# A change to a kernel

A Trainium2 kernel in Tile for eight cores. Each change is traced through the code before it is run; then its result is given, and at the end why.

## The inputs

From the reference program:

~~~python
kernel_name = 'mk_sandwich_d1_jaxref_r4_343e3b'
_drawn_inputs = setup_float32
def setup_float32(seed: int=0):
    np.random.seed(seed)
    _w = jnp.asarray
    def _L0_attn_setup():
        import jax, jax.numpy as jnp
        import numpy as np
        H = 16
        G = 4
        THETA = 10000.0
        def _rope(x, cos, sin):
            x0 = x[..., ::2]
            x1 = x[..., 1::2]
            r0 = x0 * cos - x1 * sin
            r1 = x0 * sin + x1 * cos
            return jnp.stack([r0, r1], axis=-1).reshape(x.shape)
        key = jax.random.key(0)
        ks = jax.random.split(key, 5)
        B, S, D = (2, 512, 256)
        return {'x': jax.random.normal(ks[0], (B, S, D), jnp.float32), 'Wq': jax.random.normal(ks[1], (D, D), jnp.float32) * 0.02, 'Wk': jax.random.normal(ks[2], (D, D // G), jnp.float32) * 0.02, 'Wv': jax.random.normal(ks[3], (D, D // G), jnp.float32) * 0.02, 'Wo': jax.random.normal(ks[4], (D, D), jnp.float32) * 0.02}
    _L0_attn_in = _L0_attn_setup()
    def _L0_ffn_setup():
        import jax, jax.numpy as jnp
        import numpy as np
        THRESH_FACTOR = 0.7
        def ternary_quantize(w):
            delta = THRESH_FACTOR * jnp.mean(jnp.abs(w))
            return jnp.where(w > delta, 1.0, jnp.where(w < -delta, -1.0, 0.0)).astype(w.dtype)
        key = jax.random.key(0)
        k1, k2, k3 = jax.random.split(key, 3)
        B, S, D_IN, D_OUT = (8, 1024, 256, 256)
        inp = {'input': jax.random.normal(k1, (B, S, D_IN), dtype=jnp.float32), 'weight': jax.random.normal(k2, (D_OUT, D_IN), dtype=jnp.float32) * (1.0 / np.sqrt(D_IN)), 'alpha': jnp.ones((1,), dtype=jnp.float32), 'bias': jax.random.normal(k3, (D_OUT,), dtype=jnp.float32) * (1.0 / np.sqrt(D_IN))}
        return inp
    _L0_ffn_in = _L0_ffn_setup()
    _d = {'L0_attn_x': _L0_attn_in['x'], 'L0_attn_Wq': _L0_attn_in['Wq'], 'L0_attn_Wk': _L0_attn_in['Wk'], 'L0_attn_Wv': _L0_attn_in['Wv'], 'L0_attn_Wo': _L0_attn_in['Wo'], 'L0_ffn_weight': _L0_ffn_in['weight'], 'L0_ffn_alpha': _L0_ffn_in['alpha'], 'L0_ffn_bias': _L0_ffn_in['bias']}
    _x0 = _d['L0_attn_x']
    _d['L0_attn_x'] = jax.random.normal(jax.random.fold_in(jax.random.key(0), 1), (8, 1024, 256), dtype=_x0.dtype)
    del _x0
    return _d
def setup_float32(seed=0):
    import zlib
    import numpy as np
    out = dict(_drawn_inputs(seed))
    spreads = {}
    factors = {'L0_attn_Wq': 3.738, 'L0_attn_Wk': 3.697, 'L0_ffn_bias': 8.0}
    for name, (base, spread) in spreads.items():
        noise = np.random.default_rng([zlib.crc32(name.encode()), seed]).standard_normal(out[name].shape)
        drawn = base * np.exp(spread * noise) if base else spread * noise
        out[name] = jnp.asarray(drawn.astype(out[name].dtype))
    for name, factor in factors.items():
        out[name] = (out[name] * factor).astype(out[name].dtype)
    return out
def setup_inputs():
    return {k: jnp.asarray(v).astype(jnp.bfloat16) for k, v in setup_float32(0).items()}
~~~

## The kernel

This version passes the check below.

~~~python
import numpy as np
import ml_dtypes
from concourse import mybir
B, S, D = 8, 1024, 256
H, G, HKV, HD = 16, 4, 4, 16
NT = 8
CHUNKS = [(0, 2), (2, 6), (6, 7), (7, 8)]
LAG = 2
AF = mybir.ActivationFunctionType
ALU = mybir.AluOpType
AX = mybir.AxisListType
def input_shard_spec():
    return {"L0_attn_x": (("core_a", "core_b", "hbm"), None, None)}
def _tables():
    inv = (1.0 / np.power(np.float32(10000.0), np.arange(0, D, 2, dtype=np.float32) / np.float32(D))).astype(np.float32)
    tok = np.arange(S).reshape(128, NT).T.reshape(-1)
    ang = (tok.astype(np.float32)[:, None] * inv[None, :]).astype(np.float32).astype(np.float64)
    cos, sin = np.cos(ang), np.sin(ang)
    sign = np.where(np.arange(HD) % 2 == 0, -1.0, 1.0)
    q = np.zeros((128, HKV, S))
    for g in range(HKV):
        for hh in range(G):
            f = (g * G + hh) * (HD // 2) + np.arange(HD) // 2
            q[hh * 32:hh * 32 + 16, g] = cos[:, f].T
            q[hh * 32 + 16:hh * 32 + 32, g] = (sin[:, f] * sign[None, :]).T
    k = np.zeros((128, S))
    f = np.arange(HD) // 2
    for g in range(HKV):
        k[g * 16:g * 16 + 16] = cos[:, f].T
        k[64 + g * 16:64 + g * 16 + 16] = (sin[:, f] * sign[None, :]).T
    rep = np.zeros((128, HKV, 128))
    for g in range(HKV):
        for c in range(128):
            rep[g * 16 + c % 16, g, c] = 1.0
            rep[64 + g * 16 + c % 16, g, c] = 1.0
    bf = ml_dtypes.bfloat16
    return q.astype(bf), k.astype(bf), rep.astype(bf), np.eye(128).astype(bf)
def kernel(tc, ins, outs):
    nc = tc.nc
    bf, f32 = mybir.dt.bfloat16, mybir.dt.float32
    qtab_np, ktab_np, rep_np, id_np = _tables()
    qtab_d = nc.inline_tensor(qtab_np, name="qtab")
    ktab_d = nc.inline_tensor(ktab_np, name="ktab")
    rep_d = nc.inline_tensor(rep_np, name="rep")
    id_d = nc.inline_tensor(id_np, name="ident")
    x_d = ins["L0_attn_x"]
    out_d = outs[0]
    groups = [list(range(8))]
    ET = mybir.EngineType
    PE, DVE, ACT, POOL = ET.PE, ET.DVE, ET.Activation, ET.Pool
    import contextlib
    with contextlib.ExitStack() as es:
        cst = es.enter_context(tc.sbuf_pool(name="cst", bufs=1))
        wk = es.enter_context(tc.sbuf_pool(name="wk", bufs=4))
        pp = es.enter_context(tc.sbuf_pool(name="pp", bufs=7))
        sp = es.enter_context(tc.psum_pool(name="sp", bufs=2))
        avp = es.enter_context(tc.psum_pool(name="avp", bufs=1))
        mp = es.enter_context(tc.psum_pool(name="mp", bufs=1))
        x_sb = cst.tile([128, NT, D], bf, name="x_sb")
        xv = x_d[0].rearrange("(p t) d -> p t d", p=128)
        ident = cst.tile([128, 128], bf, name="ident")
        wk_raw = cst.tile([128, 2, 64], bf, name="wk_raw")
        wq_raw = cst.tile([128, 2, D], bf, name="wq_raw")
        ktab = cst.tile([128, S], bf, name="ktab_sb")
        rep = cst.tile([128, HKV, 128], bf, name="rep_sb")
        qtab = cst.tile([128, HKV, S], bf, name="qtab_sb")
        wv = cst.tile([128, 2, 64], bf, name="wv")
        wo = cst.tile([128, 2, D], bf, name="wo")
        fw = cst.tile([128, 2, D], bf, name="fw")
        bias = cst.tile([128, D], bf, name="bias")
        alpha = cst.tile([128, 1], bf, name="alpha")
        warm = cst.tile([128, 1], f32, name="warm")
        eps = cst.tile([128, 1], f32, name="eps")
        nc.vector.memset(eps[:], 1e-5)
        def wview(k):
            return ins[k][:, :].rearrange("(j p) n -> p j n", p=128)
        c0 = CHUNKS[0][1] * 128
        nc.scalar.dma_start(out=wk_raw[:], in_=wview("L0_attn_Wk"))
        nc.scalar.dma_start(out=wq_raw[:], in_=wview("L0_attn_Wq"))
        nc.scalar.activation(warm[:], eps[:], AF.Sqrt)
        nc.gpsimd.dma_start(out=ident[:], in_=id_d[:])
        nc.sync.dma_start(out=x_sb[:, 0:2], in_=xv[:, 0:2])
        nc.sync.dma_start(out=x_sb[:, 2:4], in_=xv[:, 2:4])
        nc.sync.dma_start(out=ktab[:], in_=ktab_d[:])
        nc.sync.dma_start(out=rep[:], in_=rep_d[:])
        nc.sync.dma_start(out=qtab[:, 0, 0:c0], in_=qtab_d[:, 0, 0:c0])
        nc.sync.dma_start(out=x_sb[:, 4:6], in_=xv[:, 4:6])
        nc.sync.dma_start(out=x_sb[:, 6:8], in_=xv[:, 6:8])
        nc.sync.dma_start(out=wv[:], in_=wview("L0_attn_Wv"))
        nc.sync.dma_start(out=qtab[:, 1:, 0:c0], in_=qtab_d[:, 1:, 0:c0])
        nc.sync.dma_start(out=qtab[:, :, c0:], in_=qtab_d[:, :, c0:])
        nc.sync.dma_start(out=wo[:], in_=wview("L0_attn_Wo"))
        nc.sync.dma_start(out=fw[:], in_=wview("L0_ffn_weight"))
        nc.sync.dma_start(out=bias[:], in_=ins["L0_ffn_bias"][None, :].to_broadcast([128, D]))
        nc.sync.dma_start(out=alpha[:], in_=ins["L0_ffn_alpha"][None, :].to_broadcast([128, 1]))
        nhalf = cst.tile([128, 8], f32, name="nhalf")
        nc.vector.memset(nhalf[:], -0.5)
        vext = cst.tile([128, NT, HKV, 17], bf, name="vext")
        nc.vector.memset(vext[:, :, :, 16:17], 1.0)
        onesm = cst.tile([128, 128], f32, name="onesm")
        nc.vector.memset(onesm[:], 0.7 / (D * D))
        wkk = cst.tile([128, 2, 2, 64], bf, name="wkk")
        wqq = [cst.tile([128, 2, G, 2, HD], bf, name=f"wqq{g}") for g in range(HKV)]
        def stack_k():
            nc.gpsimd.tensor_copy(wkk[:, :, 0], wk_raw[:])
            for e in range(2):
                nc.gpsimd.tensor_copy(wkk[:, :, 1].rearrange("p j (c e) -> p j c e", e=2)[:, :, :, e],
                                      wk_raw[:].rearrange("p j (c e) -> p j c e", e=2)[:, :, :, 1 - e])
        def stack_q(g):
            for j in range(2):
                wq_v = wq_raw[:, j, g * 64:(g + 1) * 64].rearrange("p (h c) -> p h c", c=HD)
                nc.gpsimd.tensor_copy(wqq[g][:, j, :, 0], wq_v)
                for e in range(2):
                    nc.gpsimd.tensor_copy(wqq[g][:, j, :, 1].rearrange("p h (c e) -> p h c e", e=2)[:, :, :, e],
                                          wq_v.rearrange("p h (c e) -> p h c e", e=2)[:, :, :, 1 - e])
        xnT = cst.tile([128, 2, S], bf, name="xnT")
        krep = cst.tile([128, HKV, S], bf, name="krep")
        qrot = cst.tile([128, HKV, S], bf, name="qrot")
        def bank(big, dt, shape):
            n = int(np.prod(shape))
            per = 512 if dt == f32 else 1024
            if big == 2:
                t = avp.tile([128, per], dt, name="av")
            elif big:
                t = sp.tile([128, 3 * per], dt, name="s_ps")
            else:
                t = mp.tile([128, per], dt, name="m_ps")
            v = t[:, 0:n]
            if len(shape) == 2:
                v = v.rearrange("p (a b) -> p a b", a=shape[0])
            if len(shape) == 3:
                v = v.rearrange("p (a b c) -> p a b c", a=shape[0], b=shape[1])
            return v
        sd0 = []
        def rstd_act(mv, n, nm):
            sd = wk.tile([128, n], f32, name=f"sd{nm}")
            nc.scalar.activation(sd[:], mv[:, :, 1], AF.Sqrt, bias=eps[:, 0:1])
            sd0.append(sd)
            r = wk.tile([128, n], f32, name=f"r{nm}")
            nc.vector.reciprocal(r[:], sd[:])
            return r
        def rstd_pool(mv, n, nm):
            ve = wk.tile([128, n], f32, name=f"ve{nm}")
            nc.gpsimd.tensor_scalar(ve[:], mv[:, :, 1], 1e-5, 1.0, ALU.add, ALU.mult)
            r = wk.tile([128, n], f32, name=f"rp{nm}")
            nc.gpsimd.tensor_tensor(r[:], ve[:], nhalf[:, 0:n], ALU.pow)
            return r
        def stats(srcs, nm):
            n = len(srcs)
            st = wk.tile([128, n, 6], f32, name=f"st_{nm}")
            mv = wk.tile([128, n, 2], f32, name=f"mv_{nm}")
            for i, s in enumerate(srcs):
                nc.vector.bn_stats(st[:, i], s)
            for i, s in enumerate(srcs):
                nc.vector.bn_aggr(mv[:, i], st[:, i])
            return mv
        def q_proj(g, t0, t1, big=False):
            n = (t1 - t0) * 128
            cs = slice(t0 * 128, t1 * 128)
            q_ps = bank(big, f32, [n])
            for j in range(2):
                nc.tensor.matmul(q_ps, lhsT=wqq[g][:, j].rearrange("p h a c -> p (h a c)"),
                                 rhs=xnT[:, j, cs], start=j == 0, stop=j == 1)
            nc.vector.tensor_tensor(qrot[:, g, cs], q_ps, qtab[:, g, cs], ALU.mult)
        kp = cst.tile([128, S], bf, name="kp")
        def k_rep(g, t0, t1, act, big):
            cs = slice(t0 * 128, t1 * 128)
            kr_ps = bank(big, f32, [(t1 - t0) * 128])
            nc.tensor.matmul(kr_ps, lhsT=rep[:, g], rhs=kp[:, cs], start=True, stop=True)
            if act:
                nc.scalar.copy(krep[:, g, cs], kr_ps)
            else:
                nc.vector.tensor_copy(krep[:, g, cs], kr_ps)
        def v_proj(t0, n):
            v_ps = bank(2, f32, [n, 64])
            for i in range(n):
                t = t0 + i
                for j in range(2):
                    nc.tensor.matmul(v_ps[:, i], lhsT=xnT[:, j, t * 128:(t + 1) * 128], rhs=wv[:, j], start=j == 0, stop=j == 1)
            nc.vector.tensor_copy(vext[:, t0:t0 + n, :, 0:16], v_ps.rearrange("p t (g c) -> p t g c", g=HKV))
        xc = cst.tile([128, NT, D], f32, name="xc")
        mvs = {}
        fr = {}
        FB = {0: 1, 2: 0, 4: 2, 6: 0}
        def f_stats(t0):
            mv = stats([x_sb[:, t0 + i] for i in range(2)], f"x{t0}")
            for i in range(2):
                mvs[t0 + i] = mv[:, i, 0:1]
            fr[t0] = rstd_act(mv, 2, f"x{t0}") if t0 == 0 else rstd_pool(mv, 2, f"x{t0}")
        def f_norm(t0):
            xT_ps = bank(FB[t0], bf, [2, 256])
            for i in range(2):
                t = t0 + i
                xn = wk.tile([128, D], bf, name="xn")
                nc.vector.tensor_scalar(xn[:], x_sb[:, t], mvs[t], fr[t0][:, i:i + 1], ALU.subtract, ALU.mult)
                for j in range(2):
                    nc.tensor.transpose(xT_ps[:, j, i * 128:(i + 1) * 128], xn[:, j * 128:(j + 1) * 128], ident[:])
            fr[t0] = xT_ps
        def f_copy(t0):
            nc.vector.tensor_copy(xnT[:, :, t0 * 128:(t0 + 2) * 128], fr[t0])
        def f_k(t0):
            cs = slice(t0 * 128, (t0 + 2) * 128)
            k_ps = bank(2 if t0 == 0 else FB[t0], f32, [256])
            for j in range(2):
                nc.tensor.matmul(k_ps, lhsT=wkk[:, j].rearrange("p a c -> p (a c)"), rhs=xnT[:, j, cs], start=j == 0, stop=j == 1)
            nc.vector.tensor_tensor(kp[:, cs], k_ps, ktab[:, cs], ALU.mult)
        woc = cst.tile([128, 2, D], bf, name="woc")
        wT = cst.tile([128, 2, D], bf, name="wT")
        bc = cst.tile([128, D], f32, name="bc")
        def centre(dst, src, nm):
            n = src.shape[1]
            sm = wk.tile([128, n], f32, name=f"sm{nm}")
            nc.vector.tensor_reduce(sm[:], src, axis=AX.X, op=ALU.add)
            nc.vector.tensor_scalar(sm[:], sm[:], 1.0 / D, None, ALU.mult)
            for j in range(n):
                nc.vector.tensor_scalar(dst[:, j], src[:, j], sm[:, j:j + 1], None, ALU.subtract)
        def ternary():
            rs = wk.tile([128, 1], f32, name="rs")
            nc.vector.tensor_reduce(rs[:], fw[:].rearrange("p a b -> p (a b)"), axis=AX.X, op=ALU.add, apply_absolute_value=True)
            d_ps = bank(False, f32, [1])
            nc.tensor.matmul(d_ps, lhsT=onesm[:], rhs=rs[:], start=True, stop=True)
            dl = wk.tile([128, 2], f32, name="dl")
            nc.vector.tensor_copy(dl[:, 0:1], d_ps)
            nc.vector.tensor_scalar(dl[:, 1:2], d_ps, -1.0, None, ALU.mult)
            al = wk.tile([128, 1], f32, name="al")
            nc.vector.tensor_copy(al[:], alpha[:])
            ta = wk.tile([128, 2, D], bf, name="ta")
            tb = wk.tile([128, 2, D], bf, name="tb")
            nc.vector.tensor_scalar(ta[:], fw[:], dl[:, 0:1], al[:, 0:1], ALU.is_gt, ALU.mult)
            nc.vector.tensor_scalar(tb[:], fw[:], dl[:, 1:2], al[:, 0:1], ALU.is_lt, ALU.mult)
            nc.vector.tensor_tensor(ta[:], ta[:], tb[:], ALU.subtract)
            w_ps = bank(False, bf, [2, D])
            for jo in range(2):
                for ji in range(2):
                    nc.tensor.transpose(w_ps[:, ji, jo * 128:(jo + 1) * 128], ta[:, jo, ji * 128:(ji + 1) * 128], ident[:])
            wt = wk.tile([128, 2, D], bf, name="wt")
            nc.vector.tensor_copy(wt[:], w_ps)
            centre(wT, wt[:], "t")
        res = cst.tile([128, NT, D], bf, name="res")
        on = cst.tile([128, NT, D], bf, name="on")
        items = []
        group_of = {}
        for ci, (t0, t1) in enumerate(CHUNKS):
            kpb = 4 // (t1 - t0)
            gps = [(0, 1), (2, 3)] if ci == 0 else [(g,) for g in range(HKV)]
            for gp in gps:
                for k0 in range(0, NT, kpb):
                    for g in gp:
                        for h in range(G):
                            items.append((ci, g, h, list(range(k0, k0 + kpb))))
                for g in gp:
                    group_of[ci, g] = gp
        batches = [items[i:i + 3] for i in range(0, len(items), 3)]
        live = {}
        def scores(b):
            its = batches[b]
            s_ps = sp.tile([128, 3, 512], f32, name="s_ps")
            for k in range(4):
                for i, (ci, g, h, ks) in enumerate(its):
                    t0, t1 = CHUNKS[ci]
                    n = (t1 - t0) * 128
                    if k < len(ks):
                        nc.tensor.matmul(s_ps[:, i, k * n:(k + 1) * n], lhsT=krep[32 * h:32 * h + 32, g, ks[k] * 128:(ks[k] + 1) * 128],
                                         rhs=qrot[32 * h:32 * h + 32, g, t0 * 128:t1 * 128], start=True, stop=True)
            live[b] = s_ps
        def expo(b):
            p_sb = pp.tile([128, 3, 512], bf, name="p_sb")
            m = len(batches[b])
            nc.scalar.activation(p_sb[:, 0:m], live[b][:, 0:m], AF.Exp, scale=1.0 / 16.0)
            live[b] = p_sb
        avs = {}
        def opens(b, i):
            ci, g, h, ks = batches[b][i]
            return h == 0 and ks[0] == 0 and g == group_of[ci, g][0]
        def av(b, i):
            ci, g, h, ks = batches[b][i]
            gp = group_of[ci, g]
            t0, t1 = CHUNKS[ci]
            nq = t1 - t0
            nh = G * len(gp)
            hh = (g - gp[0]) * G + h
            n = nq * 128
            if opens(b, i):
                avs[ci, gp] = avp.tile([128, 512], f32, name="av")
            avv = avs[ci, gp][:, 0:nq * nh * 17].rearrange("p (t h c) -> p t h c", t=nq, h=nh)
            for k, kt in enumerate(ks):
                for q in range(nq):
                    first = kt == 0 and hh == 0 and q == 0
                    last = kt == NT - 1 and hh == nh - 1 and q == nq - 1
                    nc.tensor.matmul(avv[:, q, hh], lhsT=live[b][:, i, k * n + q * 128:k * n + (q + 1) * 128], rhs=vext[:, kt, g],
                                     start=first, stop=last, skip_group_check=True)
            if last:
                rc = wk.tile([128, nq, nh, 1], f32, name=f"rc{nq}")
                nc.vector.reciprocal(rc[:], avv[:, :, :, 16:17])
                nc.vector.tensor_tensor(on[:, t0:t1, gp[0] * 64:(gp[-1] + 1) * 64].rearrange("p t (h c) -> p t h c", h=nh),
                                        avv[:, :, :, 0:16], rc[:].to_broadcast([128, nq, nh, 16]), ALU.mult)
        def post(t, n, big, part=None):
            rstd = rstd_act if big else rstd_pool
            st = {}
            ts = range(n)
            def s1():
                onT = wk.tile([128, n, 2, 128], bf, name=f"onT{n}")
                o_ps = bank(big, bf, [n, 2, 128])
                for i in ts:
                    for j in range(2):
                        nc.tensor.transpose(o_ps[:, i, j], on[:, t + i, j * 128:(j + 1) * 128], ident[:])
                nc.vector.tensor_copy(onT[:], o_ps)
                st["onT"] = onT
            def s2():
                y_ps = bank(big, f32, [n, D])
                for i in ts:
                    for j in range(2):
                        nc.tensor.matmul(y_ps[:, i], lhsT=st["onT"][:, i, j], rhs=woc[:, j], start=j == 0, stop=j == 1)
                mv = stats([y_ps[:, i] for i in ts], f"y{n}")
                r = rstd(mv, n, f"y{n}")
                st["xb"] = wk.tile([128, n, D], bf, name=f"xb{n}")
                st["x1"] = wk.tile([128, n, D], f32, name=f"x1{n}")
                for i in ts:
                    nc.vector.scalar_tensor_tensor(st["xb"][:, i], y_ps[:, i], r[:, i:i + 1], xc[:, t + i], ALU.mult, ALU.add)
                for i in ts:
                    nc.vector.scalar_tensor_tensor(st["x1"][:, i], y_ps[:, i], r[:, i:i + 1], x_sb[:, t + i], ALU.mult, ALU.add)
            def s3():
                t_ps = bank(big, bf, [n, 2, 128])
                for i in ts:
                    for j in range(2):
                        nc.tensor.transpose(t_ps[:, i, j], st["xb"][:, i, j * 128:(j + 1) * 128], ident[:])
                xT = wk.tile([128, n, 2, 128], bf, name=f"xT{n}")
                nc.vector.tensor_copy(xT[:], t_ps)
                st["xT"] = xT
                mv = stats([st["xb"][:, i] for i in ts], f"w{n}")
                st["r2"] = rstd(mv, n, f"w{n}")
            def s4():
                z_ps = bank(big, f32, [n, D])
                for i in ts:
                    for j in range(2):
                        nc.tensor.matmul(z_ps[:, i], lhsT=st["xT"][:, i, j], rhs=wT[:, j], start=j == 0, stop=j == 1)
                z = wk.tile([128, n, D], f32, name=f"z{n}")
                for i in ts:
                    nc.vector.scalar_tensor_tensor(z[:, i], z_ps[:, i], st["r2"][:, i:i + 1], bc[:], ALU.mult, ALU.add)
                mv = stats([z[:, i] for i in ts], f"z{n}")
                r = rstd(mv, n, f"z{n}")
                for i in ts:
                    nc.vector.scalar_tensor_tensor(res[:, t + i], z[:, i], r[:, i:i + 1], st["x1"][:, i], ALU.mult, ALU.add)
            return [s1, s2, s3, s4]
        def send(t0, t1):
            n = (t1 - t0) * D
            ev = cst.tile([128, 8, n], bf, name=f"ev{t0}")
            src = res[:, t0:t1].rearrange("p t d -> p (t d)")
            with tc.collective(replica_groups=groups, shared_outs=[ev[:]], sems=1) as cc:
                (recv,) = cc.sems
                inc = cc.remote_dma_broadcast_einops(ev[:], src, remote_sem=recv, repeat="R p f -> S p R f")
                cc.wait_inc(recv, inc, acquire=[ev[:]])
            ov = out_d.rearrange("r (p t) d -> p r t d", p=128)
            nc.sync.dma_start(out=ov[:, :, t0:t1], in_=ev[:].rearrange("p r (t d) -> p r t d", d=D))
        nb = len(batches)
        start_of = {}
        for b, its in enumerate(batches):
            for ci, g, h, ks in its:
                start_of.setdefault((ci, g), b)
        bg = {}
        def at(b, fn):
            bg.setdefault(min(max(b, 0), nb - 1), []).append(fn)
        bb = 4
        for g in range(2, HKV):
            at(bb, lambda g=g: q_proj(g, *CHUNKS[0]))
            at(bb, lambda g=g: k_rep(g, 0, 4, False, False))
            at(bb + 1, lambda g=g: k_rep(g, 4, 8, False, False))
            bb += 2
        for g in range(HKV):
            at(bb, lambda g=g: q_proj(g, *CHUNKS[1]))
            bb += 1
        at(bb, lambda: centre(woc, wo[:], "o"))
        bb += 1
        at(bb, ternary)
        bb += 2
        at(bb, lambda: centre(bc[:, None], bias[:, None], "b"))
        for g in range(HKV):
            at(bb, lambda g=g: q_proj(g, 6, 8))
            bb += 1
        for ci in range(len(CHUNKS) - 1):
            t0, t1 = CHUNKS[ci]
            b0 = start_of[ci + 1, 0] + LAG + 2
            for t in range(t0, t1, 2):
                sts = post(t, min(2, t1 - t), False)
                for off, s in zip((0, 1, 3, 4), sts):
                    at(b0 + off, s)
                b0 += 5
            at(b0, lambda t0=t0, t1=t1: send(t0, t1))
        with tc.manual_schedule(engines={PE, DVE, ACT, POOL}):
            stack_k()
            stack_q(0)
            f_stats(0)
            nc.scalar.activation(warm[:], sd0[0][:, 0:1], AF.Exp)
            f_norm(0)
            stack_q(1)
            f_stats(2)
            f_copy(0)
            f_stats(4)
            f_k(0)
            q_proj(0, *CHUNKS[0])
            k_rep(0, 0, 2, True, True)
            q_proj(1, *CHUNKS[0])
            f_norm(2)
            k_rep(1, 0, 2, False, 2)
            scores(0)
            expo(0)
            f_norm(4)
            f_copy(2)
            scores(1)
            expo(1)
            f_stats(6)
            f_k(2)
            f_copy(4)
            k_rep(0, 2, 4, False, False)
            f_k(4)
            k_rep(1, 2, 4, False, False)
            scores(2)
            expo(2)
            f_norm(6)
            k_rep(0, 4, 6, False, 2)
            f_copy(6)
            k_rep(1, 4, 6, False, 2)
            scores(3)
            expo(3)
            f_k(6)
            v_proj(0, 4)
            k_rep(0, 6, 8, False, False)
            k_rep(1, 6, 8, False, False)
            v_proj(4, 4)
            for g in range(2, HKV):
                stack_q(g)
        tc.no_sync_barrier()
        for t in range(NT):
            nc.gpsimd.tensor_scalar(xc[:, t], x_sb[:, t], mvs[t], 1.0, ALU.subtract, ALU.mult)
        queue = []
        done_av = 0
        for b in range(3, nb + LAG + 1):
            if 3 <= b < nb - 1:
                scores(b + 1)
            if 3 < b < nb:
                expo(b)
            if b == nb - 1:
                nc.scalar.activation(warm[:], live[b][:, 0, 0:1], AF.Sqrt)
            while done_av < min(nb, b - (LAG if b < nb - 4 else 1) + 1):
                queue += [(done_av, i) for i in range(len(batches[done_av]))]
                done_av += 1
            while queue:
                qb, qi = queue[0]
                if opens(qb, qi) and qb == b - LAG and 0 < qb < nb - 8:
                    break
                queue.pop(0)
                av(qb, qi)
            for fn in bg.get(b, []):
                fn()
        t0, t1 = CHUNKS[-1]
        for s in post(t0, t1 - t0, True):
            s()
        send(t0, t1)
~~~

## The check

Each version is built for the chip and then run in the instruction-level simulator with its race detector on. The run must end, and the outputs must be finite and agree with the reference within bounds. A version can fail by a data race, a semaphore race, a deadlock, NaN or inf, wrong values, a read of memory that it has not written, or a refusal by the build. The simulator fills memory that was never written with NaN and refuses most reads of bytes that still belong to an earlier tile. Tile gives a tile its slot at its first write; tiles of one tag take their slots in the order in which the code first writes them, while other ready work may be reordered; a deadlock over slots is found when the kernel is built.

## Change 1, to the kernel above

~~~diff
--- before.py
+++ after.py
@@ -4,8 +4,8 @@
 B, S, D = 8, 1024, 256
 H, G, HKV, HD = 16, 4, 4, 16
 NT = 8
-CHUNKS = [(0, 2), (2, 6), (6, 7), (7, 8)]
-LAG = 2
+CHUNKS = [(0, 2), (2, 4), (4, 6), (6, 7), (7, 8)]
+LAG = 1
 AF = mybir.ActivationFunctionType
 ALU = mybir.AluOpType
 AX = mybir.AxisListType
@@ -187,23 +187,37 @@
             for i in range(2):
                 mvs[t0 + i] = mv[:, i, 0:1]
             fr[t0] = rstd_act(mv, 2, f"x{t0}") if t0 == 0 else rstd_pool(mv, 2, f"x{t0}")
-        def f_norm(t0):
-            xT_ps = bank(FB[t0], bf, [2, 256])
+        def f_xn(t0):
+            fr[t0] = [fr[t0]]
             for i in range(2):
                 t = t0 + i
                 xn = wk.tile([128, D], bf, name="xn")
-                nc.vector.tensor_scalar(xn[:], x_sb[:, t], mvs[t], fr[t0][:, i:i + 1], ALU.subtract, ALU.mult)
+                nc.vector.tensor_scalar(xn[:], x_sb[:, t], mvs[t], fr[t0][0][:, i:i + 1], ALU.subtract, ALU.mult)
+                fr[t0].append(xn)
+        def f_tr(t0):
+            xT_ps = bank(FB[t0], bf, [2, 256])
+            for i in range(2):
                 for j in range(2):
-                    nc.tensor.transpose(xT_ps[:, j, i * 128:(i + 1) * 128], xn[:, j * 128:(j + 1) * 128], ident[:])
+                    nc.tensor.transpose(xT_ps[:, j, i * 128:(i + 1) * 128], fr[t0][1 + i][:, j * 128:(j + 1) * 128], ident[:])
             fr[t0] = xT_ps
         def f_copy(t0):
             nc.vector.tensor_copy(xnT[:, :, t0 * 128:(t0 + 2) * 128], fr[t0])
-        def f_k(t0):
+        def f_kmm(t0):
             cs = slice(t0 * 128, (t0 + 2) * 128)
             k_ps = bank(2 if t0 == 0 else FB[t0], f32, [256])
             for j in range(2):
                 nc.tensor.matmul(k_ps, lhsT=wkk[:, j].rearrange("p a c -> p (a c)"), rhs=xnT[:, j, cs], start=j == 0, stop=j == 1)
-            nc.vector.tensor_tensor(kp[:, cs], k_ps, ktab[:, cs], ALU.mult)
+            fr[t0] = k_ps
+        def f_kmul(t0):
+            cs = slice(t0 * 128, (t0 + 2) * 128)
+            nc.vector.tensor_tensor(kp[:, cs], fr[t0], ktab[:, cs], ALU.mult)
+        def k_rep2(t0, where):
+            cs = slice(t0 * 128, (t0 + 2) * 128)
+            kr_ps = bank(where, f32, [2, 256])
+            for g in range(2):
+                nc.tensor.matmul(kr_ps[:, g], lhsT=rep[:, g], rhs=kp[:, cs], start=True, stop=True)
+            for g in range(2):
+                nc.vector.tensor_copy(krep[:, g, cs], kr_ps[:, g])
         woc = cst.tile([128, 2, D], bf, name="woc")
         wT = cst.tile([128, 2, D], bf, name="wT")
         bc = cst.tile([128, D], f32, name="bc")
@@ -214,6 +228,7 @@
             nc.vector.tensor_scalar(sm[:], sm[:], 1.0 / D, None, ALU.mult)
             for j in range(n):
                 nc.vector.tensor_scalar(dst[:, j], src[:, j], sm[:, j:j + 1], None, ALU.subtract)
+        tern = []
         def ternary():
             rs = wk.tile([128, 1], f32, name="rs")
             nc.vector.tensor_reduce(rs[:], fw[:].rearrange("p a b -> p (a b)"), axis=AX.X, op=ALU.add, apply_absolute_value=True)
@@ -229,6 +244,9 @@
             nc.vector.tensor_scalar(ta[:], fw[:], dl[:, 0:1], al[:, 0:1], ALU.is_gt, ALU.mult)
             nc.vector.tensor_scalar(tb[:], fw[:], dl[:, 1:2], al[:, 0:1], ALU.is_lt, ALU.mult)
             nc.vector.tensor_tensor(ta[:], ta[:], tb[:], ALU.subtract)
+            tern.append(ta)
+        def ternary2():
+            ta = tern[0]
             w_ps = bank(False, bf, [2, D])
             for jo in range(2):
                 for ji in range(2):
@@ -250,7 +268,7 @@
                             items.append((ci, g, h, list(range(k0, k0 + kpb))))
                 for g in gp:
                     group_of[ci, g] = gp
-        batches = [items[i:i + 3] for i in range(0, len(items), 3)]
+        batches = [items[0:3], items[3:6], items[6:8]] + [items[i:i + 3] for i in range(8, len(items), 3)]
         live = {}
         def scores(b):
             its = batches[b]
@@ -306,11 +324,14 @@
                         nc.tensor.transpose(o_ps[:, i, j], on[:, t + i, j * 128:(j + 1) * 128], ident[:])
                 nc.vector.tensor_copy(onT[:], o_ps)
                 st["onT"] = onT
-            def s2():
-                y_ps = bank(big, f32, [n, D])
-                for i in ts:
-                    for j in range(2):
-                        nc.tensor.matmul(y_ps[:, i], lhsT=st["onT"][:, i, j], rhs=woc[:, j], start=j == 0, stop=j == 1)
+            def s2(i):
+                if i == 0:
+                    st["y"] = bank(big, f32, [n, D])
+                y_ps = st["y"]
+                for j in range(2):
+                    nc.tensor.matmul(y_ps[:, i], lhsT=st["onT"][:, i, j], rhs=woc[:, j], start=j == 0, stop=j == 1)
+                if i < n - 1:
+                    return
                 mv = stats([y_ps[:, i] for i in ts], f"y{n}")
                 r = rstd(mv, n, f"y{n}")
                 st["xb"] = wk.tile([128, n, D], bf, name=f"xb{n}")
@@ -329,11 +350,14 @@
                 st["xT"] = xT
                 mv = stats([st["xb"][:, i] for i in ts], f"w{n}")
                 st["r2"] = rstd(mv, n, f"w{n}")
-            def s4():
-                z_ps = bank(big, f32, [n, D])
-                for i in ts:
-                    for j in range(2):
-                        nc.tensor.matmul(z_ps[:, i], lhsT=st["xT"][:, i, j], rhs=wT[:, j], start=j == 0, stop=j == 1)
+            def s4(i):
+                if i == 0:
+                    st["z"] = bank(big, f32, [n, D])
+                z_ps = st["z"]
+                for j in range(2):
+                    nc.tensor.matmul(z_ps[:, i], lhsT=st["xT"][:, i, j], rhs=wT[:, j], start=j == 0, stop=j == 1)
+                if i < n - 1:
+                    return
                 z = wk.tile([128, n, D], f32, name=f"z{n}")
                 for i in ts:
                     nc.vector.scalar_tensor_tensor(z[:, i], z_ps[:, i], st["r2"][:, i:i + 1], bc[:], ALU.mult, ALU.add)
@@ -341,7 +365,49 @@
                 r = rstd(mv, n, f"z{n}")
                 for i in ts:
                     nc.vector.scalar_tensor_tensor(res[:, t + i], z[:, i], r[:, i:i + 1], st["x1"][:, i], ALU.mult, ALU.add)
-            return [s1, s2, s3, s4]
+            return [s1] + [lambda i=i: s2(i) for i in ts] + [s3] + [lambda i=i: s4(i) for i in ts]
+        lst = {}
+        def last_early(t):
+            o_ps = bank(0, bf, [128])
+            nc.tensor.transpose(o_ps, on[:, t, 0:128], ident[:])
+            lst["T"] = wk.tile([128, 2, 128], bf, name="onTl")
+            nc.vector.tensor_copy(lst["T"][:, 0], o_ps)
+        def rstd_sq(src, nm):
+            junk = wk.tile([128, D], bf, name="junk")
+            ss = wk.tile([128, 1], f32, name=f"ss{nm}")
+            nc.scalar.activation(junk[:], src, AF.Square, accum_out=ss[:])
+            sd = wk.tile([128, 1], f32, name=f"sl{nm}")
+            nc.scalar.activation(sd[:], ss[:], AF.Sqrt, bias=eps[:, 0:1], scale=1.0 / D)
+            r = wk.tile([128, 1], f32, name=f"rl{nm}")
+            nc.vector.reciprocal(r[:], sd[:])
+            return r
+        def last_y0():
+            lst["y"] = bank(1, f32, [D])
+            nc.tensor.matmul(lst["y"], lhsT=lst["T"][:, 0], rhs=woc[:, 0], start=True, stop=False)
+        def last(t):
+            o_ps = bank(0, bf, [128])
+            nc.tensor.transpose(o_ps, on[:, t, 128:256], ident[:])
+            nc.vector.tensor_copy(lst["T"][:, 1], o_ps)
+            y_ps = lst["y"]
+            nc.tensor.matmul(y_ps, lhsT=lst["T"][:, 1], rhs=woc[:, 1], start=False, stop=True)
+            r = rstd_sq(y_ps, "y")
+            xb = wk.tile([128, D], bf, name="xbl")
+            nc.vector.scalar_tensor_tensor(xb[:], y_ps, r[:, 0:1], xc[:, t], ALU.mult, ALU.add)
+            t_ps = bank(0, bf, [2, 128])
+            for j in range(2):
+                nc.tensor.transpose(t_ps[:, j], xb[:, j * 128:(j + 1) * 128], ident[:])
+            xT = wk.tile([128, 2, 128], bf, name="xTl")
+            nc.vector.tensor_copy(xT[:], t_ps)
+            r2 = rstd_sq(xb[:], "w")
+            z_ps = bank(1, f32, [D])
+            for j in range(2):
+                nc.tensor.matmul(z_ps, lhsT=xT[:, j], rhs=wT[:, j], start=j == 0, stop=j == 1)
+            x1 = wk.tile([128, D], f32, name="x1l")
+            nc.vector.scalar_tensor_tensor(x1[:], y_ps, r[:, 0:1], x_sb[:, t], ALU.mult, ALU.add)
+            z = wk.tile([128, D], f32, name="zl")
+            nc.vector.scalar_tensor_tensor(z[:], z_ps, r2[:, 0:1], bc[:], ALU.mult, ALU.add)
+            r = rstd_sq(z[:], "z")
+            nc.vector.scalar_tensor_tensor(res[:, t], z[:], r[:, 0:1], x1[:], ALU.mult, ALU.add)
         def send(t0, t1):
             n = (t1 - t0) * D
             ev = cst.tile([128, 8, n], bf, name=f"ev{t0}")
@@ -360,99 +426,104 @@
         bg = {}
         def at(b, fn):
             bg.setdefault(min(max(b, 0), nb - 1), []).append(fn)
-        bb = 4
-        for g in range(2, HKV):
-            at(bb, lambda g=g: q_proj(g, *CHUNKS[0]))
-            at(bb, lambda g=g: k_rep(g, 0, 4, False, False))
-            at(bb + 1, lambda g=g: k_rep(g, 4, 8, False, False))
-            bb += 2
-        for g in range(HKV):
-            at(bb, lambda g=g: q_proj(g, *CHUNKS[1]))
-            bb += 1
-        at(bb, lambda: centre(woc, wo[:], "o"))
-        bb += 1
-        at(bb, ternary)
-        bb += 2
-        at(bb, lambda: centre(bc[:, None], bias[:, None], "b"))
-        for g in range(HKV):
-            at(bb, lambda g=g: q_proj(g, 6, 8))
-            bb += 1
+        for i, fn in enumerate([
+            lambda: q_proj(2, 0, 2), lambda: k_rep(2, 0, 4, False, False), lambda: k_rep(2, 4, 8, False, False),
+            lambda: q_proj(3, 0, 2), lambda: k_rep(3, 0, 4, False, False), lambda: k_rep(3, 4, 8, False, False),
+            lambda: q_proj(0, 2, 4), lambda: q_proj(1, 2, 4), ternary, lambda: q_proj(2, 2, 4), lambda: q_proj(3, 2, 4), ternary2,
+        ]):
+            at(4 + i + (i > 8), fn)
+        at(7, lambda: centre(woc, wo[:], "o"))
+        at(9, lambda: centre(bc[:, None], bias[:, None], "b"))
+        qs = [(g, t0) for t0 in (4, 6) for g in range(HKV)]
+        for i, (g, t0) in enumerate(qs):
+            at(start_of[1, 0] + 2 * i + 1, lambda g=g, t0=t0: q_proj(g, t0, t0 + 2))
         for ci in range(len(CHUNKS) - 1):
             t0, t1 = CHUNKS[ci]
+            n = t1 - t0
             b0 = start_of[ci + 1, 0] + LAG + 2
-            for t in range(t0, t1, 2):
-                sts = post(t, min(2, t1 - t), False)
-                for off, s in zip((0, 1, 3, 4), sts):
-                    at(b0 + off, s)
-                b0 += 5
-            at(b0, lambda t0=t0, t1=t1: send(t0, t1))
-        with tc.manual_schedule(engines={PE, DVE, ACT, POOL}):
-            stack_k()
-            stack_q(0)
-            f_stats(0)
-            nc.scalar.activation(warm[:], sd0[0][:, 0:1], AF.Exp)
-            f_norm(0)
-            stack_q(1)
-            f_stats(2)
-            f_copy(0)
-            f_stats(4)
-            f_k(0)
-            q_proj(0, *CHUNKS[0])
-            k_rep(0, 0, 2, True, True)
-            q_proj(1, *CHUNKS[0])
-            f_norm(2)
-            k_rep(1, 0, 2, False, 2)
-            scores(0)
-            expo(0)
-            f_norm(4)
-            f_copy(2)
-            scores(1)
-            expo(1)
-            f_stats(6)
-            f_k(2)
-            f_copy(4)
-            k_rep(0, 2, 4, False, False)
-            f_k(4)
-            k_rep(1, 2, 4, False, False)
-            scores(2)
-            expo(2)
-            f_norm(6)
-            k_rep(0, 4, 6, False, 2)
-            f_copy(6)
-            k_rep(1, 4, 6, False, 2)
-            scores(3)
-            expo(3)
-            f_k(6)
-            v_proj(0, 4)
-            k_rep(0, 6, 8, False, False)
-            k_rep(1, 6, 8, False, False)
-            v_proj(4, 4)
-            for g in range(2, HKV):
-                stack_q(g)
-        tc.no_sync_barrier()
-        for t in range(NT):
-            nc.gpsimd.tensor_scalar(xc[:, t], x_sb[:, t], mvs[t], 1.0, ALU.subtract, ALU.mult)
-        queue = []
-        done_av = 0
-        for b in range(3, nb + LAG + 1):
-            if 3 <= b < nb - 1:
-                scores(b + 1)
-            if 3 < b < nb:
-                expo(b)
-            if b == nb - 1:
-                nc.scalar.activation(warm[:], live[b][:, 0, 0:1], AF.Sqrt)
-            while done_av < min(nb, b - (LAG if b < nb - 4 else 1) + 1):
-                queue += [(done_av, i) for i in range(len(batches[done_av]))]
-                done_av += 1
-            while queue:
-                qb, qi = queue[0]
-                if opens(qb, qi) and qb == b - LAG and 0 < qb < nb - 8:
-                    break
-                queue.pop(0)
+            offs = (0, 2, 3, 7, 9, 10, 13) if n == 2 else (0, 1, 4, 5, 7)
+            for off, s in zip(offs, post(t0, n, False)):
+                at(b0 + off, s)
+            at(b0 + offs[-1], lambda t0=t0, t1=t1: send(t0, t1))
+        tl = CHUNKS[-1][0]
+        at(start_of[len(CHUNKS) - 1, 2] + LAG + 2, lambda: last_early(tl))
+        with tc.manual_schedule(engines={PE}):
+            with tc.manual_schedule(engines={DVE, ACT, POOL}):
+                stack_k()
+                stack_q(0)
+                f_stats(0)
+                nc.scalar.activation(warm[:], sd0[0][:, 0:1], AF.Exp)
+                f_xn(0)
+                f_tr(0)
+                stack_q(1)
+                f_stats(2)
+                f_copy(0)
+                f_kmm(0)
+                q_proj(0, 0, 2)
+                f_stats(4)
+                f_kmul(0)
+                k_rep(0, 0, 2, True, True)
+                f_xn(2)
+                k_rep(1, 0, 2, False, 2)
+                q_proj(1, 0, 2)
+                scores(0)
+                expo(0)
+                f_tr(2)
+                f_xn(4)
+                scores(1)
+                expo(1)
+                f_copy(2)
+                f_kmm(2)
+                f_stats(6)
+                f_tr(4)
+                f_kmul(2)
+                f_copy(4)
+                k_rep2(2, 0)
+                f_kmm(4)
+                scores(2)
+                expo(2)
+                f_kmul(4)
+                f_xn(6)
+                k_rep2(4, 2)
+                f_tr(6)
+                scores(3)
+                expo(3)
+                f_copy(6)
+                v_proj(0, 4)
+                f_kmm(6)
+                f_kmul(6)
+                k_rep2(6, 0)
+                v_proj(4, 4)
+                for g in range(2, HKV):
+                    stack_q(g)
+            tc.no_sync_barrier()
+            for t in range(NT):
+                nc.gpsimd.tensor_scalar(xc[:, t], x_sb[:, t], mvs[t], 1.0, ALU.subtract, ALU.mult)
+            queue = []
+            done_av = 0
+            for b in range(3, nb):
+                if b < nb - 1:
+                    scores(b + 1)
+                if b > 3:
+                    expo(b)
+                if b == nb - 1:
+                    nc.scalar.activation(warm[:], live[b][:, 0, 0:1], AF.Sqrt)
+                while done_av <= b - LAG:
+                    queue += [(done_av, i) for i in range(len(batches[done_av]))]
+                    done_av += 1
+                npop = 0
+                while queue:
+                    qb, qi = queue[0]
+                    if (opens(qb, qi) and qb == b - LAG and 0 < qb) or npop >= 5:
+                        break
+                    queue.pop(0)
+                    npop += 1
+                    av(qb, qi)
+                for fn in bg.get(b, []):
+                    fn()
+            last_y0()
+            queue += [(nb - 1, i) for i in range(len(batches[nb - 1]))]
+            for qb, qi in queue:
                 av(qb, qi)
-            for fn in bg.get(b, []):
-                fn()
-        t0, t1 = CHUNKS[-1]
-        for s in post(t0, t1 - t0, True):
-            s()
-        send(t0, t1)
+            last(tl)
+        send(tl, tl + 1)
~~~

### Trace

1. Hunks in order.
 - `CHUNKS` becomes five chunks and `LAG` becomes 1.
 - `f_norm` splits into `f_xn` (tag `xn`) and `f_tr` (PSUM by `FB`). `f_k` splits into `f_kmm`/`f_kmul`. `k_rep2` puts two groups in one bank.
 - `ternary` splits at `ta`, passed on through `tern`.
 - `batches` gets a short third batch of two items.
 - `s2` and `s4` of `post` become one closure per token, with the PSUM tile kept in `st["y"]` and `st["z"]`.
 - `last_early`, `rstd_sq`, `last_y0` and `last` are new (among their tags `onTl`, `junk`, `xbl`, `xTl`, `x1l`, `zl`, and PSUM tags `m_ps`, `s_ps`).
 - The background schedule is recomputed, an outer `manual_schedule(engines={PE})` wraps nearly everything, and the `av` loop pops at most five items per trip.

2. Batch numbers. Chunks 0 to 2 have `kpb` 2, so 4·4·4 = 64 items each; chunks 3 and 4 have `kpb` 4, so 32 each; 256 in all. The first three batches hold 3+3+2 = 8 items, and then 248/3 gives 83 batches, so `nb` = 86. Item 64 is in batch 3 + 56//3 = 21, so `start_of[1, 0]` = 21. Likewise item 128 is in batch 43, item 192 in 64, item 224 in 75 and item 240 in 80.

3. Short batch 2: does anything read its missing third item? `scores` iterates `its`, and `expo` uses `m = len(batches[b])`, so only `[:, 0:2]` is written and read. Batch 3 holds items 8 to 10 with `ks` = [2, 3]; `k_rep2(2, 0)` wrote those `krep` columns earlier. This closes.

4. Prologue PSUM. Tag `m_ps` has one slot: `q_proj(0)`, `q_proj(1)`, `f_tr(2)` to `f_copy(2)`, `f_kmm(2)` to `f_kmul(2)`, `k_rep2(2, 0)`, `f_tr(6)` to `f_copy(6)`, `f_kmm(6)` to `f_kmul(6)`, `k_rep2(6, 0)`. Between `f_kmm(2)` and `f_kmul(2)` stands only `f_tr(4)`, and `FB[4]` is 2, the `av` tag. On `av`: `f_kmm(0)`, its `f_kmul(0)`, `k_rep(1, 0, 2, ...)`, `f_tr(4)`, `f_copy(4)`, `f_kmm(4)`, `f_kmul(4)`, `k_rep2(4, 2)`, `v_proj`. Each is read before the next is opened.

5. `xn` has four slots: at `f_xn(4)` the slots of token pair 0 come free after `f_tr(0)`, and `f_xn(6)` takes those of pair 2 after `f_tr(2)`. Both transposes are earlier in the code, so this closes.

6. `k_rep2`: two matmuls with `start=True` in one bank. The Trainium skill's PSUM page says that such a start clears the written bits of the bank and not the data. Each group is a single matmul on its own columns, so nothing later adds to a cleared sum.

7. `post` for two tokens. `return [s1] + [lambda i=i: s2(i) ...] + [s3] + [...s4(i)...]` gives s1, s2(0), s2(1), s3, s4(0), s4(1), matched with offsets 0, 2, 3, 7, 9, 10; `send` is at 13. `st["y"]` is opened by s2(0) and read by s2(1); `st["z"]` is opened by s4(0) and read by s4(1). Both come from `bank(big, ...)` with `big` False, hence tag `m_ps` of `mp`, `bufs=1`. Question: does anything open another `m_ps` tile between the halves?

8. For chunk 0, `b0 = start_of[ci + 1, 0] + LAG + 2` = 21 + 1 + 2 = 24. So s1 is at 24, s2 at 26 and 27, s3 at 31, s4 at 33 and 34. The projections are at `start_of[1, 0] + 2 * i + 1`: 22, 24, 26, 28, 30, 32, 34, 36. Each runs `q_proj(g, t0, t0 + 2)` with `big=False`, which opens `m_ps`.

9. The y pair: at trip 26 the projection was appended before s2(0), because the `qs` loop precedes the chunk loop. It therefore runs first, and then y opens. Trip 27 has only s2(1). This pair closes.

10. The z pair: s4(0) at trip 33 writes `z_ps[:, 0]` in the only `m_ps` slot. `bg[34]` is [`q_proj` with i = 6, that is (2, 6), then s4(1)]. So `q_proj(2, 6, 8)` asks for an `m_ps` slot while z is open. Z is released only after its last accessors: the matmuls of `z_ps[:, 1]` and the two `scalar_tensor_tensor` reads in s4(1), which the code issues after the projection.

11. Can reordering rescue it? The loop stands under `with tc.manual_schedule(engines={PE})`, so TensorE keeps the order of the code: s4(0) matmuls, the trip-34 scores and `av` matmuls, the `q_proj` matmul, then the s4(1) matmuls. The `q_proj` matmul waits for the release of z, and z's release waits for s4(1) behind it on the same engine. The order of first writes within the tag also puts z before q. The cycle does not depend on timing. `min(max(b, 0), nb - 1)` does not move 33 or 34.

12. Other chunks. Chunk 1: `b0` = 46, z at 55 and 56; no projection is left there. Chunk 2: `b0` = 67, z at 76 and 77; chunk 3's `b0` = 78. Both close. `last_early` at 80 + 3 = 83 follows the one-token s4 in that trip, where z is opened and read in one closure. `ternary` at 12 and `ternary2` at 16 hold no PSUM between them.

13. `last`. `last_y0` takes one `s_ps` slot, freed by `expo(84)`, and z takes the other, freed by `expo(85)`; y stays open until `x1l`, before any third request. `on[:, t, 0:128]` is written by groups 0 and 1, whose final `av` runs about trip 81 or 82, since five pops per trip outrun three arrivals; `last_early` reads at 83.

14. Space. `cst` is about 98752 bytes, `pp` 21504, and `wk` four times about 20600; the total is near 203000 against about 208 KiB. It fits. The `Square` activations read PSUM or SBUF on ScalarE and write SBUF, which is legal.

15. Ranking: the `m_ps` cycle at trip 34 is certain on every schedule that keeps TensorE in code order, and a cycle over slots is found at the build, before any value is computed. No other fault was found. The forecast is a deadlock in which `q_proj(2, 6, 8)` waits for the slot of chunk 0's `z_ps`.

Verdict before the run: it deadlocks (chance of passing: 4 in 100).

### Result

The version deadlocked.

~~~text
concourse.bass_interp.DeadlockException: Deadlock detected!
Tile m_ps_1237 (needed by I-1238, InstMatmult from kernel.py::162) is waiting for a slot of tag 'm_ps' (without tag= or offset=, a tile's tag is its name) of pool 'mp' (bufs=1); all of that tag's slots are held by m_ps_1204.
If the tiles on a line above must be live at the same time, raise bufs= for their tag or give some of them another tag.
Core 0, ins I-1239, InstMatmult from kernel.py::162 deadlocked waiting for instruction I-1238, InstMatmult from kernel.py::162 to start in instruction I-1239
Core 0, ins I-1240, InstTensorTensor from kernel.py::164 deadlocked waiting for instruction I-1239, InstMatmult from kernel.py::162 to complete in instruction I-1240
Core 0, ins I-1241, InstMatmult from kernel.py::358 deadlocked waiting for instruction I-1239, InstMatmult from kernel.py::162 to start in instruction I-1241
Core 0, ins I-1242, InstMatmult from kernel.py::358 deadlocked waiting for instruction I-1241, InstMatmult from kernel.py::358 to start in instruction I-1242
Core 0, ins I-1244, InstTensorScalarPtr from kernel.py::363 deadlocked waiting for instruction I-1242, InstMatmult from kernel.py::358 to complete in instruction I-1244
Core 0, ins I-1245, InstTensorScalarPtr from kernel.py::363 deadlocked waiting for instruction I-1242, InstMatmult from kernel.py::358 to complete in instruction I-1245
Core 0, ins I-1245, InstTensorScalarPtr from kernel.py::363 deadlocked waiting for instruction I-1244, InstTensorScalarPtr from kernel.py::363 to start in instruction I-1245
Core 0, ins I-1248, InstBNStats from kernel.py::153 deadlocked waiting for instruction I-1244, InstTensorScalarPtr from kernel.py::363 to complete in instruction I-1248
Core 0, ins I-1249, InstBNStats from kernel.py::153 deadlocked waiting for instruction I-1245, InstTensorScalarPtr from kernel.py::363 to complete in instruction I-1249
Core 0, ins I-1250, InstBNStatsAggregate from kernel.py::155
~~~

## Trying a fix

Step 10 found this fault: `m_ps_1204` is chunk 0's `st["z"]`, and `m_ps_1237`, needed by I-1238 at line 162, belongs to `q_proj(2, 6, 8)` in trip 34. I-1241 and I-1242 at line 358 are the blocked second half of z. The printed message is cut.

~~~diff
--- before.py
+++ after.py
@@ -442,5 +442,5 @@
             n = t1 - t0
             b0 = start_of[ci + 1, 0] + LAG + 2
-            offs = (0, 2, 3, 7, 9, 10, 13) if n == 2 else (0, 1, 4, 5, 7)
+            offs = (0, 2, 3, 7, 8, 9, 13) if n == 2 else (0, 1, 4, 5, 7)
             for off, s in zip(offs, post(t0, n, False)):
                 at(b0 + off, s)
~~~

Chunk 0's z now spans trips 32 and 33. The projection of trip 32 is appended before `s4(0)`, trip 33 has none, and that of trip 34 follows the release. The halves fall at 54 and 55 for chunk 1, and at 75 and 76 for chunk 2, all free of other `m_ps` users. `s3` stays one trip ahead. No space is added. The remaining risk is a race or wrong value in the new tail or five sends. Chance of passing: 87 in 100.

The patched version passed the check.

The pass confirms that keeping chunk 0's z pair clear of the projection in trip 34 cures the fault for the check; the patched version was not run on a chip. The race or wrong value feared in the new tail or the five sends did not show. The patch gives up one of the two trips between `s3` and `s4(0)`. Moving the projection of trip 34 in the `qs` loop is another place to mend.

## Why change 1 failed

The deciding rule, from the message and the code, is that, with one slot and TensorE held in code order, a matmul that opens a second tile of the tag deadlocks if it stands after the first tile's first write and before TensorE work that the release of the first tile still needs. Before the change one closure held all of `s4`, so no callback could come between the two halves of z.

On a chip. The build stops while the instructions are being ordered, so no program exists and nothing reaches a chip.

The trace in hindsight. The forecast was right. Steps 10 and 11 decided it, by finding the projection between the two halves and TensorE held in code order.

Step 4 has one false phrase: between `f_kmm(2)` and `f_kmul(2)` "stands only `f_tr(4)`". `f_stats(6)` stands there as well; it opens no PSUM tile, so the step's conclusion survives.

The first batches of the chunks (21, 43, 64, 75) and that of item 240 (80) recount correctly. The patched version leaves the prologue, `k_rep2` and `last` unchanged, so its pass settles those doubts for the check.

To carry over. When a stage that fills one PSUM tile is split over several scheduled trips, list every other user of that tag in the trips between the first write and the last read, including callbacks registered earlier for the closing trip. With one slot and TensorE held in code order, a single matmul there that opens a tile of the tag closes a cycle if TensorE work that the first tile's release needs comes after it in the code. If only reads on other engines remain, and they need nothing from the matmul itself or from TensorE behind it, directly or through an engine held in code order, the matmul merely waits for them.
